# A change to a kernel

A Trainium2 kernel in raw Bass. Each change is traced through the code before it is run; then its result is given, and at the end why.

## The inputs

From the reference program:

~~~python
kernel_name = 'mk_conv_attn_hybrid_d2_conv_nchw512_r4_2ff3ba'
~~~

The reference program's inputs, by name, type and shape:

~~~text
x: float32 [16, 128, 32, 32]
L0_conv_width: float32 []
L0_conv_damp: float32 []
L1_attn_W_q: float32 [128, 128]
L1_attn_W_k: float32 [128, 128]
L1_attn_W_v: float32 [128, 128]
L1_attn_W_out: float32 [128, 128]
L1_ffn_gfc1_w: float32 [128, 128]
L1_ffn_gfc1_b: float32 [128]
L1_ffn_gfc2_w: float32 [8, 128]
L1_ffn_gfc2_b: float32 [8]
L1_ffn_W1: float32 [512, 128]
L1_ffn_b1: float32 [512]
L1_ffn_W2: float32 [128, 512]
L1_ffn_b2: float32 [128]
L1_ffn_ln_g: float32 [128]
L1_ffn_ln_b: float32 [128]
L1_ffn_tv_W1: float32 [8, 512, 128]
L1_ffn_tv_b1: float32 [8, 512]
L1_ffn_tv_W2: float32 [8, 128, 512]
L1_ffn_tv_b2: float32 [8, 128]
L1_ffn_tv_ln_g: float32 [8, 128]
L1_ffn_tv_ln_b: float32 [8, 128]
~~~

## The kernel

This version passes the check below. Parts that the changes do not touch are left out, as marked.

~~~python
from contextlib import ExitStack
import numpy as np
import concourse.bass as bass
from concourse import mybir
F32 = mybir.dt.float32
F16 = mybir.dt.float16
BF16 = mybir.dt.bfloat16
ALU = mybir.AluOpType
ACT = mybir.ActivationFunctionType
AX = mybir.AxisListType
B, C, T = 16, 128, 1024
P = 128
TILES = T // P
NT = B * TILES
HALF = 4
NHALF = NT // HALF
NH, DH = 8, 16
VW = DH + 1
NP = NH // 2
F, E = 512, 8
FC = F // P
SCOPE = 63
WS = 32.0
# ... lines 24 to 28 left out
FO = F // FI
DO = C // FI
BW = F * C // P
# ... lines 32 to 47 stand in the diff
                    ("hidden_2", 0), ("hidden_hi_2", 0), ("finish", 3)]
FFN_VECTOR_ORDER = [("copy_b1", 0), ("stats", 2), ("hidden_lo_0", 1), ("hidden_lo_2", 1), ("add_up", 3),
# ... lines 50 to 52 left out
def before(stage, other):
    names = [name for name, _ in TENSOR_ORDER]
    skew = dict(TENSOR_ORDER)
    return skew[other] - skew[stage] + (0 if names.index(other) < names.index(stage) else 1)
# ... lines 57 to 91 left out
def build(nc, d):
    top = ExitStack()
    with top:
        def sb(ctx, name, shape, dt=F32):
            return ctx.enter_context(nc.sbuf_tensor(name, shape, dt))
        def sem(name):
            return top.enter_context(nc.semaphore(name))
        kc = sb(top, "consts", [P, NCONST])
        identb = sb(top, "ident_bf16", [P, P], BF16)
        identh = sb(top, "ident_f16", [P, P], F16)
        ident_ws = sb(top, "ident_f16_scaled", [P, P], F16)
        maskb = sb(top, "mask_bf16", [P, P], BF16)
# ... lines 104 to 110 left out
        gf1b = sb(top, "gate1_b", [P, 1])
# ... lines 112 to 115 left out
        t9b1 = sb(top, "tv_b1_and_b1", [E + 1, F])
        t9b2 = sb(top, "tv_b2_and_b2", [E + 1, C])
        lng = sb(top, "ln_gain_rows", [P, C])
        lnb = sb(top, "ln_bias_col", [P, 1])
# ... lines 120 to 127 stand in the diff
        def kcol(name, rows=P):
            return kc[0:rows, COL[name][0]:COL[name][1]]
        s_const = sem("const_loaded")
        s_scal = sem("scalars_loaded")
        s_wts = sem("square_weights_loaded")
        s_small = sem("small_weights_loaded")
        NSMALL = 16 * (1 + 8 + 2 + E)
        s_inv = sem("inverse_ready")
# ... lines 136 to 138 left out
        ones_set = sem("ones_set")
# ... lines 140 to 145 left out
        base_placed = sem("base_rows_placed")
        rows_cleared = sem("base_rows_cleared")
        s_dch = sem("setup_vector_chain")
        s_ach = sem("setup_scalar_chain")
        s_pch = sem("setup_tensor_chain")
        s_gch = sem("setup_gpsimd_chain")
        early = ExitStack()
        with ExitStack() as su:
# ... lines 154 to 160 stand in the diff
            l9b = sb(early, "ln_b_rows", [E + 1, C])
            bw = sb(early, "base_ffn_weights", [P, 2, BW])
            bwh = sb(early, "base_ffn_hi", [P, 2, BW], F16)
            bwl = sb(early, "base_ffn_lo", [P, 2, BW], F16)
# ... lines 165 to 172 left out
            pa = su.enter_context(nc.psum_tensor("setup_psum", [P, 8, 512], F32))
            SQ = ["L1_attn_W_q", "L1_attn_W_k", "L1_attn_W_v", "L1_attn_W_out", "L1_ffn_gfc1_w"]
            with nc.Block() as block:
                @block.sync
                def _(sp):
# ... lines 178 to 241 left out
                def _(pool):
                    pool.wait_ge(s_dch, 5)
                    nc.gpsimd.tensor_tensor(v[:, 4:5], v[:, 14:15], kc[:, COL["mhalf"][0]:COL["mhalf"][0] + 1], ALU.pow)\
# ... lines 245 to 251 stand in the diff
                    nc.gpsimd.memset(w2s[:, :], 0.0).then_inc(rows_cleared, 1)
                @block.scalar
                def _(act):
                    act.wait_ge(s_dch, 3)
                    nc.scalar.activation(v[:, 9:10], v[:, 2:3], ACT.Exp, scale=-0.5).then_inc(s_ach, 1)
                    act.wait_ge(s_base, 32)
                    nc.scalar.activation(bwh[:, :, :], bw[:, :, :], ACT.Copy, scale=WS).then_inc(s_bhi, 1)
                @block.tensor
                def _(pe):
# ... lines 261 to 264 left out
                    for i in range(5):
                        last = nc.tensor.transpose(pa[:, 2 + i // 4, (i % 4) * 128:(i % 4) * 128 + 128], wsq[:, i, :],
# ... lines 267 to 275 left out
        with early, ExitStack() as pa_:
            xh = sb(pa_, "x_hi", [P, 2, HALF * P], F16)
            xl = sb(pa_, "x_lo", [P, 2, HALF * P], F16)
            eq = sb(pa_, "exp_qk", [P, 4, 2 * C])
            rq = sb(pa_, "relu_qk", [P, 4, 2 * C])
            qk = sb(pa_, "qk_f32", [P, 4, 2 * C])
# ... lines 282 to 292 stand in the diff
            gjunk = sb(pa_, "gate_hidden", [P, P])
            tvs = sb(pa_, "tv_share", [P, 2, TVW])
            p_in = pa_.enter_context(nc.psum_tensor("p_in", [P, 2, 512], F32))
            p_m1 = pa_.enter_context(nc.psum_tensor("p_m1", [P, 512], F32))
            p_a = pa_.enter_context(nc.psum_tensor("p_a", [P, NH * P], F32))
            p_o = pa_.enter_context(nc.psum_tensor("p_o", [P, 512], F32))
            p_s = pa_.enter_context(nc.psum_tensor("p_s", [P, 512], F32))
            p_m2 = pa_.enter_context(nc.psum_tensor("p_m2", [P, 512], F32))
# ... lines 301 to 342 stand in the diff
                        sp.wait_ge(xl_ready, TILES // 2 * b + 2 * (hf + 1))
                        sp.dma_start(xf[:, hf, :], d["x"][bass.ds((b + 1) * P, P), hf * HALF * P:(hf + 1) * HALF * P])\
# ... lines 345 to 358 stand in the diff
                        tv_rows(b + 1)
                    def tv_rows(b):
                        for i, src in enumerate((d["L1_ffn_tv_W1"].rearrange("e (i o) d -> (e i) (o d)", i=FI),
                                                 d["L1_ffn_tv_W2"].rearrange("e (i o) f -> (e i) (o f)", i=FI))):
                            sp.dma_start(tvs[:, i, :], src[:, bass.ds(b * TVW, TVW)]).then_inc(tv_loaded, 16)
                    def store(b, t):
# ... lines 365 to 375 left out
                    for dst, tvn, base in ((l9g, "tv_ln_g", "ln_g"), (l9b, "tv_ln_b", "ln_b"),
                                           (t9b1, "tv_b1", "b1"), (t9b2, "tv_b2", "b2")):
                        sp.dma_start(dst[0:E, :], d["L1_ffn_" + tvn]).then_inc(s_small, 16)
                        sp.dma_start(dst[E:E + 1, :], d["L1_ffn_" + base].unsqueeze(0)).then_inc(s_small, 16)
                    sp.dma_start(gf1b[:, :], d["L1_ffn_gfc1_b"].unsqueeze(1)).then_inc(s_small, 16)
                    sp.dma_start(gf2b[:, :], d["L1_ffn_gfc2_b"].unsqueeze(1)).then_inc(s_small, 16)
# ... lines 382 to 392 stand in the diff
                            .then_inc(base_stored, 16)
                    sp.wait_ge(base_stored, 32)
                    sp.wait_ge(rows_cleared, 1)
                    for i, rows in enumerate((w1s, w2s)):
                        for part in range(2):
# ... lines 398 to 419 stand in the diff
                                    at_least(pe, s_, cap(n - before(stage, other) + 1))
                        else:
                            for s_ in uses[previous]:
                                pe.wait_ge(s_, n - before(stage, previous) + 1)
                    def conv(b, t):
# ... lines 425 to 430 left out
                        o, cols = p_m1[:, 2 * P:3 * P], slice(j * P, (j + 1) * P)
# ... lines 432 to 434 left out
                    def project(b, t):
# ... lines 436 to 443 left out
                        cols = slice(j * P, (j + 1) * P)
                        mm(p_in[:, t % 2, 0:3 * C], xh[:, hf, cols], wh[:, C:4 * C], start=True, stop=False)
                        mm(p_in[:, t % 2, 0:3 * C], xh[:, hf, cols], wl[:, C:4 * C], start=False, stop=False)
                        mm(p_in[:, t % 2, 0:3 * C], xl[:, hf, cols], wh[:, C:4 * C], start=False, stop=True).then_inc(in_done, 1)
                    def state(b, t):
# ... lines 449 to 451 left out
                        pe.wait_ge(lo_ready, n + 1)
                        pe.wait_ge(khi_ready, n + 1)
                        pe.wait_ge(vlo_ready, n + 1)
# ... lines 455 to 486 stand in the diff
                            pe.wait_ge(ahi_ready[eo], n + 1)
                            pe.wait_ge(alo_ready[eo], n + 1)
                        at_least(pe, o_ready, n)
# ... lines 490 to 496 stand in the diff
                            mm(num[:, h, 0:DH], hi, vp[:, t, h, VW:VW + DH], start=False, stop=False,
                               skip_group_check=True)
                            last = mm(num[:, h, :], lo, vp[:, t, h, 0:VW], start=False, stop=True,
                                      skip_group_check=True)
                        if t:
                            for a in range(NP):
                                for part in range(2):
                                    last = mm(p_o[:, 2 * VW * a:2 * VW * (a + 1)], qkT[:, t % 4, 0, a, :],
                                              sp2[:, (t - 1) % 4, part, a, :], start=False, stop=True,
                                              skip_group_check=True)
                        last.then_inc(av_done, 1)
                    def turn_out(b, t):
# ... lines 509 to 511 left out
                        nc.tensor.transpose(p_m2[:, 0:P], o_[:, t % 2, :], ident).then_inc(ot_done, 1)
                    def out_project(b, t):
                        n = TILES * b + t
                        hf, j = t // HALF, t % HALF
                        bank_read("out_project", n)
                        o, cols = p_m1[:, 0:P], slice(j * P, (j + 1) * P)
                        mm(o, xh[:, hf, cols], wh[:, 0:C], start=True, stop=False)
                        mm(o, xh[:, hf, cols], wl[:, 0:C], start=False, stop=False)
# ... lines 520 to 543 stand in the diff
                    pe.wait_ge(vlo_ready, NT)
                    pe.wait_ge(s_small, NSMALL)
                    nc.tensor.transpose(p_in[:, 0, 0:E], g2n[:, :], kc[0:E, COL["ident"][0]:COL["ident"][0] + E])
                    mm(p_in[:, 0, C:2 * C], kcol("lncoef", E + 1), l9g[:, :], start=True, stop=True)
# ... lines 548 to 550 left out
                def _(act):
                    def split_x(b, t):
# ... lines 553 to 559 left out
                        cols = slice(j * P, (j + 2) * P)
                        nc.scalar.activation(xh[:, hf, cols], xf[:, hf, cols], ACT.Copy).then_inc(xh_ready, 1)
                    def tv_hi(b, t):
                        if t:
                            return
                        act.wait_ge(ones_set, 1)
                        act.wait_ge(tv_loaded, 32 * (b + 1))
                        nc.scalar.activation(tv[0][:, :, bass.ds(b * TVW, TVW)], tvs[:, :, :], ACT.Copy, scale=WS)\
                            .then_inc(tv_hi_ready, 1)
                    def read_t1(b, t):
# ... lines 570 to 576 stand in the diff
                        n = TILES * b + t
                        act.wait_ge(rstd1, n + 1)
                        act.wait_ge(in_done, n + 1)
                        at_least(act, av_done, n - TILES + 2)
                        nc.scalar.activation(vp[:, t, :, 0:DH],
                                             p_in[:, t % 2, 2 * C:3 * C].rearrange("p (h i) -> p h i", i=DH),
                                             ACT.Copy, scale=st[:, t % 4, 8:9]).then_inc(vhi_ready, 1)
                    def exp_qk(b, t):
# ... lines 585 to 590 left out
                    def relu_qk(b, t):
# ... lines 592 to 597 left out
                    def copy_out(b, t):
                        n = TILES * b + t
# ... lines 600 to 613 stand in the diff
                            at_least(act, av_done, n - 1)
                            act.wait_ge(sc_done[eo], n + 1)
# ... lines 616 to 638 stand in the diff
                        n = TILES * b + t
                        dve.wait_ge(conv_done, n + 1)
                        nc.vector.bn_stats(st[:, t % 4, 0:6], p_m1[:, 2 * P:3 * P]).then_inc(bn1, 1)
                    def mean_var1(b, t):
                        n = TILES * b + t
                        dve.wait_ge(ones_set, 1)
                        dve.wait_ge(bn1, n + 1)
                        nc.vector.bn_aggr(st[:, t % 4, 6:8], st[:, t % 4, 0:6]).then_inc(mv1, 1)
                    def tv_lo(b, t):
                        if t:
                            return
                        dve.wait_ge(tv_hi_ready, b + 1)
                        cols = bass.ds(b * TVW, TVW)
                        nc.vector.scalar_tensor_tensor(tv[1][:, :, cols], tvs[:, :, :], WS, tv[0][:, :, cols],
                                                       ALU.mult, ALU.subtract).then_inc(tv_split, 1)
                    def eps1(b, t):
# ... lines 655 to 658 left out
                    def eps2(b, t):
# ... lines 660 to 663 left out
                    def v_lo(b, t):
# ... lines 665 to 671 left out
                    def make_qk(b, t):
# ... lines 673 to 676 left out
                        nc.vector.scalar_tensor_tensor(qk[:, t % 4, :], eq[:, t % 4, :], 1.0, rq[:, t % 4, :],
                                                       ALU.min, ALU.add).then_inc(qk_ready, 1)
                    def normalise(b, t):
# ... lines 680 to 697 stand in the diff
                            at_least(dve, av_done, n - 1)
                            dve.wait_ge(ahi_ready[eo], n + 1)
                            cols = slice(eo * 512, (eo + 1) * 512)
                            nc.vector.scalar_tensor_tensor(al[:, t % 2, cols], p_a[:, cols], 0.0, ah[:, t % 2, cols],
                                                           ALU.max, ALU.subtract).then_inc(alo_ready[eo], 1)
                        return stage_
                    def denominator(b, t):
# ... lines 705 to 708 left out
                    def invert(b, t):
# ... lines 710 to 712 left out
                    def divide(b, t):
# ... lines 714 to 719 left out
                    def stats2(b, t):
                        n = TILES * b + t
                        dve.wait_ge(t1_ready, n + 1)
                        nc.vector.bn_stats(st2[:, t % 4, 0:6], yt[:, t, :]).then_inc(bn2, 1)
                    def mean_var2(b, t):
                        n = TILES * b + t
# ... lines 726 to 746 stand in the diff
                    nc.vector.tensor_copy(lnb[:, :], p_in[:, 0, 2 * C:2 * C + 1])
                    dve.wait_ge(g2_ready, 1)
                    nc.vector.tensor_copy(gf2rep[:, :, :], gf2T[:, :].unsqueeze(2).broadcast_to([P, E, FI]))
                @block.gpsimd
                def _(pool):
                    mhalf = kc[:, COL["mhalf"][0]:COL["mhalf"][0] + 1]
                    def rsqrt1(b, t):
# ... lines 754 to 757 left out
                    def rsqrt2(b, t):
                        n = TILES * b + t
# ... lines 760 to 774 stand in the diff
                        pool.wait_ge(khi_ready, n + 1)
                        for w in range(2):
                            src = qk[:, t % 4, w * C:(w + 1) * C].rearrange("p (h i) -> p h i", i=DH)
# ... lines 778 to 797 stand in the diff
                        hf, j = t // HALF, t % HALF
                        cols = slice(j * P, (j + 2) * P)
                        pool.wait_ge(xh_ready, TILES // 2 * b + t // 2 + 1)
# ... lines 801 to 808 stand in the diff
            gsum = sb(pb, "gate_hidden_batch_sums", [P, B])
            gbf = sb(pb, "gate_blocks_f32", [P, B, FI])
            gbh = sb(pb, "gate_blocks_hi", [P, B, FI], F16)
# ... lines 812 to 829 left out
            ps = pb.enter_context(nc.psum_tensor("psb", [P, 8, 512], F32))
# ... lines 831 to 843 left out
            def at_least(eng, s, value):
                if not isinstance(value, int) or value > 0:
                    eng.wait_ge(s, value)
# ... lines 847 to 936 left out
                        def stage_(g, pair, h):
                            q, bl = NQ * g + HB * pair + h, 2 * pair + h // 2
                            at_least(pe, h_ready[c], q)
                            at_least(pe, hhi_ready[c], q)
                            w = [x[:, bass.ds(bl * F + c * P, P)] for x in wm1]
                            z = [x[:, bass.ds(q * HALF * P, HALF * P)] for x in (zh, zl)]
                            mm(ps[:, c, :], w[0], z[0], start=True, stop=False)
                            mm(ps[:, c, :], w[0], z[1], start=False, stop=False)
                            mm(ps[:, c, :], w[1], z[0], start=False, stop=True).then_inc(up_done[c], 1)
                        return stage_
                    def down(j):
                        def stage_(g, pair, h):
                            q, hf, bb = NQ * g + HB * pair + h, h % 2, h // 2
                            o = ps[:, 4 + hf, j * P:(j + 1) * P]
                            cols = slice(j * P, (j + 1) * P)
                            if j == 0:
                                if hf == 0:
                                    pe.wait_ge(w2_copied, GB * g + 2 * pair + bb + 1)
                                at_least(pe, n_ready, q - 1)
                            mm(o, zh[:, bass.ds(q * HALF * P + j * P, P)], ident_ws[:, :], start=True, stop=False)
                            mm(o, zl[:, bass.ds(q * HALF * P + j * P, P)], ident_ws[:, :], start=False, stop=False)
                            mm(o, ohb[:, bb, :], b2s[:, :], start=False, stop=False)
                            for c in range(FC):
                                if j == 0:
                                    pe.wait_ge(hlo_ready[c], q + 1)
                                hi, lo = hh[:, hf, c, cols], hl[:, hf, c, cols]
                                mm(o, hi, w2b[:, bb, 0, c, :], start=False, stop=False)
                                mm(o, hi, w2b[:, bb, 1, c, :], start=False, stop=False)
                                last = mm(o, lo, w2b[:, bb, 0, c, :], start=False, stop=(c == FC - 1))
                            if j == HALF - 1:
                                last.then_inc(f2_done, 1)
# ... lines 968 to 998 left out
                        def stage_(g, pair, h):
                            q = NQ * g + HB * pair + h
                            if h % 2 == 0:
                                act.wait_ge(b1_ready, GB * g + 2 * pair + h // 2 + 1)
                            at_least(act, hlo_ready[c], q)
                            act.wait_ge(up_done[c], q + 1)
                            nc.scalar.activation(hf_[:, c, :], ps[:, c, :], ACT.Relu, bias=b1s[:, h // 2, c:c + 1],
                                                 scale=1.0 / WS).then_inc(h_ready[c], 1)
                        return stage_
                    def hidden_hi(c):
                        def stage_(g, pair, h):
                            q = NQ * g + HB * pair + h
                            if h % 2 == 0:
                                act.wait_ge(b1_ready, GB * g + 2 * pair + h // 2 + 1)
                            at_least(act, f2_done, q - 1)
                            act.wait_ge(up_done[c], q + 1)
                            nc.scalar.activation(hh[:, h % 2, c, :], ps[:, c, :], ACT.Relu,
                                                 bias=b1s[:, h // 2, c:c + 1], scale=1.0 / WS).then_inc(hhi_ready[c], 1)
# ... lines 1017 to 1087 left out
                        def stage_(g, pair, h):
                            q = NQ * g + HB * pair + h
                            at_least(dve, f2_done, q - 1)
                            dve.wait_ge(h_ready[c], q + 1)
                            nc.vector.tensor_copy(hh[:, h % 2, c, :], hf_[:, c, :]).then_inc(hhi_ready[c], 1)
                        return stage_
                    def hidden_lo(c):
                        def stage_(g, pair, h):
                            q = NQ * g + HB * pair + h
                            dve.wait_ge(h_ready[c], q + 1)
                            dve.wait_ge(hhi_ready[c], q + 1)
                            nc.vector.tensor_tensor(hl[:, h % 2, c, :], hf_[:, c, :], hh[:, h % 2, c, :], ALU.subtract)\
                                .then_inc(hlo_ready[c], 1)
# ... lines 1101 to 1182 left out
~~~

## The check

Each version is built for the chip and then run in the instruction-level simulator with its race detector on. The run must end, and the outputs must be finite and agree with the reference within bounds. A version can fail by a data race, a semaphore race, a deadlock, NaN or inf, wrong values, a read of memory that it has not written, or a refusal by the build. The simulator fills memory that was never written with NaN and refuses most reads of bytes that still belong to an earlier tile. The race detector takes semaphore waits and drains, with what follows from them, as order. Queue order serves between TensorE's matmuls and transposes, except in the row-tile case below; on another engine it does not order a compute instruction's write after an earlier compute instruction's read, whatever the distance. It also counts as data races, when nothing orders them, two engines on one PSUM bank and 32-partition quadrant, reads included; two matmuls from different row tiles of one tiling mode into one bank and quadrant; and two Pool instructions in which different Q7 cores both read or both write the same 16 partitions, the cores being counted from each operand's start partition. A wait on an engine's compute instruction covers its earlier compute instructions. Most reads of SBUF or PSUM bytes last written under another tensor's name are refused, padding included.

## Change 1, to the kernel above

~~~diff
--- before.py
+++ after.py
@@ -32,16 +32,15 @@
 TVW = FO * C // B
 EPS = 1e-5
 BIG = -1.0e30
-TENSOR_ORDER = [("conv", 0), ("project", 0), ("turn_out", 5), ("gate", 8), ("values", 4), ("turn_z", 7),
-                ("state", 2), ("out_project", 5), ("scores", 2)]
-SCALAR_ORDER = [("split_x", 0), ("relu_qk", 1), ("exp_qk", 1), ("read_t1", 6), ("v_hi", 1), ("z_hi", 8),
-                ("tv_hi", 0), ("q_hi", 1), ("scores_hi_0", 3), ("scores_hi_1", 3), ("copy_out", 5), ("gate_relu", 8)]
-VECTOR_ORDER = [("denominator", 5), ("read_state", 3), ("invert", 5), ("make_qk", 1), ("divide", 5), ("v_lo", 2),
-                ("z_lo", 8), ("stats1", 0), ("stats2", 6), ("mean_var1", 0), ("mean_var2", 6), ("eps1", 0),
-                ("normalise", 7), ("tv_lo", 0), ("scores_lo_0", 3), ("scores_lo_1", 3), ("eps2", 6)]
-GPSIMD_ORDER = [("qk_lo", 2), ("state_lo", 4), ("split_x", 0), ("rsqrt2", 7), ("state_hi", 3), ("k_hi", 1),
-                ("rsqrt1", 0)]
-SYNC_ORDER = [("turn", 2), ("load_x", 3), ("load_tv", 3), ("store", 7)]
+TENSOR_ORDER = [("conv", 0), ("scores_1", 3), ("gate", 11), ("state", 2), ("out_project", 6), ("project", 0),
+                ("turn_out", 5), ("scores_0", 3), ("values", 4)]
+SCALAR_ORDER = [("split_x", 0), ("state_hi", 3), ("exp_qk", 1), ("relu_qk", 1), ("tv_hi", 0), ("read_t1", 7),
+                ("z_hi", 10), ("scores_hi_0", 4), ("copy_out", 6), ("scores_hi_1", 3), ("gate_relu", 11), ("v_hi", 1)]
+VECTOR_ORDER = [("make_qk", 1), ("denominator", 5), ("mean_var2", 8), ("stats1", 0), ("invert", 5), ("eps2", 8),
+                ("mean_var1", 0), ("normalise", 9), ("eps1", 0), ("divide", 5), ("tv_lo", 0), ("scores_lo_0", 4),
+                ("v_lo", 1), ("scores_lo_1", 3), ("state_lo", 2), ("stats2", 7)]
+GPSIMD_ORDER = [("split_x", 0), ("qk_lo", 2), ("z_lo", 10), ("k_hi", 1), ("rsqrt2", 8), ("rsqrt1", 0), ("q_hi", 1)]
+SYNC_ORDER = [("turn", 2), ("turn_z", 10), ("load_x", 3), ("load_tv", 3), ("store", 8)]
 FFN_TENSOR_ORDER = [("up_0", 0), ("up_3", 0), ("up_1", 0), ("down_0", 1), ("down_1", 1), ("down_2", 1),
                     ("down_3", 1), ("up_2", 0), ("turn", 3)]
 FFN_SCALAR_ORDER = [("hidden_3", 0), ("hidden_1", 0), ("hidden_hi_0", 0), ("hidden_0", 0), ("normalise", 2),
@@ -120,8 +119,8 @@
         tv = [sb(top, f"tv_{s}", [P, 2, FO * C], F16) for s in ("hi", "lo")]
         w1s = sb(top, "W1_hi_lo_rows", [P, FO * C], F16)
         w2s = sb(top, "W2_hi_lo_rows", [P, DO * F], F16)
-        zh = sb(top, "zT_hi", [P, NT * P], F16)
-        zl = sb(top, "zT_lo", [P, NT * P], F16)
+        zz = sb(top, "zT_hi_lo", [P, 2, NT * P], F16)
+        zh, zl = zz[:, 0, :], zz[:, 1, :]
         ghs = sb(top, "gate_hidden_sums", [P, NT])
         cas = kc[:, COL["cas"][0]:COL["cas"][1]]
         ident = kc[:, COL["ident"][0]:COL["ident"][1]]
@@ -154,7 +153,6 @@
             xf = sb(early, "x_f32", [P, 2, HALF * P])
             pk = sb(early, "qk_parts", [P, 4, 2, NH, 4 * DH], F16)
             vp = sb(early, "v_parts", [P, 8, NH, 2 * DH + 1], F16)
-            sone = sb(early, "state_ones", [P, NP, 2 * VW])
             yt = sb(early, "t1", [P, TILES, C])
             g2n = sb(early, "gate2_rows", [E, C])
             l9g = sb(early, "ln_g_rows", [E + 1, C])
@@ -245,7 +243,6 @@
                         .then_inc(s_gch, 1)
                     for pair in range(TILES // 2):
                         nc.gpsimd.memset(yt[:, 2 * pair, 0:1], 0.0).then_inc(t1_stored[pair], 16)
-                    nc.gpsimd.memset(sone[:, :, :], 1.0)
                     nc.gpsimd.memset(pk[:, :, :, :, :], 0.0)
                     nc.gpsimd.memset(vp[:, :, :, DH:DH + 1], VS).then_inc(ones_set, 1)
                     nc.gpsimd.memset(w1s[:, :], 0.0)
@@ -282,11 +279,11 @@
             qkT = sb(pa_, "qkT_parts", [P, 4, 2, NP, P], F16)
             ah = sb(pa_, "scores_hi", [P, 2, NH * P], F16)
             al = sb(pa_, "scores_lo", [P, 2, NH * P], F16)
-            sm = sb(pa_, "state_f32", [P, 2, NP, 2 * VW])
             sp2 = sb(pa_, "state_parts", [P, 4, 2, NP, 2 * VW], F16)
             o_ = sb(pa_, "attn_out", [P, 2, C])
             oT = sb(pa_, "attn_outT", [P, 2, C])
             z_ = sb(pa_, "z", [P, 2, C])
+            zp = sb(pa_, "z_parts", [P, 4, 2, C], F16)
             st = sb(pa_, "stats1", [P, 4, 16])
             st2 = sb(pa_, "stats2", [P, 4, 16])
             dn = sb(pa_, "denominators", [P, 2, 2, NH])
@@ -301,42 +298,43 @@
             num = p_o[:, 0:NH * VW].rearrange("p (h w) -> p h w", w=VW)
             sbank = p_s[:, 0:NP * 2 * VW].rearrange("p (a w) -> p a w", w=2 * VW)
             (xh_ready, xl_ready, conv_done, in_done, bn1, mv1, ve1, rstd1, vhi_ready, exp_ready, relu_ready, vlo_ready,
-             qk_ready, qhi_ready, khi_ready, lo_ready, su_done, sm_ready, sh_ready, sp_ready,
+             qk_ready, qhi_ready, khi_ready, lo_ready, su_done, state_cleared, sh_ready, sp_ready,
              av_done, den1, den2, o_ready, ot_done, oT_ready, wo_done,
-             t1_ready, bn2, mv2, ve2, rstd2, z_ready, zt_done, zhi_ready, zlo_ready, gt_done, gate_ready) = [
+             t1_ready, bn2, mv2, ve2, rstd2, z_ready, zhi_ready, zlo_ready, gt_done, gate_ready) = [
                 sem(s) for s in (
                     "xh_ready xl_ready conv_done in_done bn1 mv1 ve1 rstd1 vhi_ready exp_ready relu_ready vlo_ready "
-                    "qk_ready qhi_ready khi_ready lo_ready su_done sm_ready sh_ready sp_ready "
+                    "qk_ready qhi_ready khi_ready lo_ready su_done state_cleared sh_ready sp_ready "
                     "av_done den1 den2 o_ready ot_done oT_ready wo_done "
-                    "t1_ready bn2 mv2 ve2 rstd2 z_ready zt_done zhi_ready zlo_ready gt_done gate_ready").split()]
+                    "t1_ready bn2 mv2 ve2 rstd2 z_ready zhi_ready zlo_ready gt_done gate_ready").split()]
             sc_done, ahi_ready, alo_ready = [[sem(f"{name}_{eo}") for eo in range(2)] for name in
                                              ("sc_done", "ahi_ready", "alo_ready")]
-            qk_turned = [sem(f"qk_turned_{i}") for i in range(4)]
+            qk_turned, z_turned = [[sem(f"{s}_{i}") for i in range(4)] for s in ("qk_turned", "z_turned")]
             tv_loaded, tv_hi_ready, tv_split = sem("tv_loaded"), sem("tv_hi_ready"), sem("tv_split")
             def at_least(eng, s, value):
                 if not isinstance(value, int) or value > 0:
                     eng.wait_ge(s, value)
-            def batch(stages, b, old=True, new=True):
+            def batch(stages, b):
                 for slot in range(TILES):
                     for k, stage_ in stages:
-                        t = slot - k
-                        if t >= 0 and new:
-                            stage_(b, t)
-                        elif t < 0 and old:
-                            stage_(b - 1, t + TILES)
+                        d, t = divmod(slot - k, TILES)
+                        if isinstance(b, int) and not 0 <= b + d < B:
+                            continue
+                        stage_(b + d, t)
             def run(eng, order, stages):
                 stages = [(skew, stages[name]) for name, skew in order]
-                batch(stages, 0, old=False)
-                with eng.Fori(1, B) as b:
+                for b in range(2):
                     batch(stages, b)
-                batch(stages, B, new=False)
+                with eng.Fori(2, B) as b:
+                    batch(stages, b)
+                for b in range(B, B + 2):
+                    batch(stages, b)
             def cap(n):
                 return min(n, NT) if isinstance(n, int) else n
             with nc.Block() as block:
                 @block.sync
                 def _(sp):
                     def load_x(b, t):
-                        if t % HALF:
+                        if t % HALF or isinstance(b, int) and b + 1 == B:
                             return
                         hf = t // HALF
                         sp.wait_ge(ones_set, 1)
@@ -345,14 +343,23 @@
                             .then_inc(x_loaded[hf], 16)
                     def turn(b, t):
                         n = TILES * b + t
-                        parts = n + 1 if isinstance(n, int) else sp.to_reg(n + 1)
+                        parts, used = (n + 1, n - 3) if isinstance(n, int) else (sp.to_reg(n + 1), sp.to_reg(n - 3))
                         sp.wait_ge(ones_set, 1)
                         sp.wait_ge(lo_ready, parts)
+                        at_least(sp, av_done, used)
                         sp.dma_start_transpose(qkT[:, t % 4, :, :, :].rearrange("p w a c -> p (w a) c"),
                                                pk[:, t % 4, :, :, :].rearrange("p w h c -> p (w h c)"))\
                             .then_inc(qk_turned[t % 4], 16)
+                    def turn_z(b, t):
+                        n = TILES * b + t
+                        parts = n + 1 if isinstance(n, int) else sp.to_reg(n + 1)
+                        sp.wait_ge(ones_set, 1)
+                        sp.wait_ge(zlo_ready, parts)
+                        sp.dma_start_transpose(zz[:, :, bass.ds(n * P, P)],
+                                               zp[:, t % 4, :, :].rearrange("p w c -> p (w c)"))\
+                            .then_inc(z_turned[t % 4], 16)
                     def load_tv(b, t):
-                        if t != 1:
+                        if t != 1 or isinstance(b, int) and b + 1 == B:
                             return
                         sp.wait_ge(ones_set, 1)
                         sp.wait_ge(tv_split, b + 1)
@@ -382,11 +389,9 @@
                     for e in range(E):
                         sp.dma_start(gf2brep[e * FI:(e + 1) * FI, :],
                                      d["L1_ffn_gfc2_b"][e:e + 1].partition_broadcast(FI)).then_inc(s_small, 16)
-                    stages = [(skew, {"load_x": load_x, "load_tv": load_tv, "store": store, "turn": turn}[name])
-                              for name, skew in SYNC_ORDER]
-                    no_loads = [(skew, {"store": store, "turn": turn}[name])
-                                for name, skew in SYNC_ORDER if not name.startswith("load")]
-                    batch(stages, 0, old=False)
+                    stages = {"load_x": load_x, "load_tv": load_tv, "store": store, "turn": turn, "turn_z": turn_z}
+                    stages = [(skew, stages[name]) for name, skew in SYNC_ORDER]
+                    batch(stages, 0)
                     for part, (done, src) in enumerate(((s_bhi, bwh), (s_blo, bwl))):
                         sp.wait_ge(done, 1)
                         sp.dma_start(d["base_parts"][part].rearrange("i p w -> p i w"), src[:, :, :])\
@@ -398,22 +403,23 @@
                             sp.dma_start(rows[part * FI:(part + 1) * FI, :],
                                          d["base_parts"][part, i].rearrange("(a r) w -> a (r w)", a=FI))\
                                 .then_inc(base_placed, 16)
-                    with sp.Fori(1, B - 1) as b:
+                    batch(stages, 1)
+                    with sp.Fori(2, B - 1) as b:
                         batch(stages, b)
-                    batch(no_loads, B - 1)
-                    batch(no_loads, B, new=False)
+                    for b in range(B - 1, B + 2):
+                        batch(stages, b)
                     for pair in range(TILES // 2):
                         sp.wait_ge(t1_stored[pair], 16 * (B + 1))
                 @block.tensor
                 def _(pe):
                     mm = nc.tensor.matmul
-                    banks = [{"conv": (bn1,), "out_project": (t1_ready,), "gate": (gate_ready,)},
-                             {"turn_out": (oT_ready,), "turn_z": (zhi_ready, zlo_ready)}]
+                    banks = [{"conv": (bn1,), "out_project": (t1_ready,)},
+                             {"turn_out": (oT_ready,), "gate": (gate_ready,)}]
                     def bank_read(stage, n):
                         uses = [u for u in banks if stage in u][0]
                         order = [name for name, _ in TENSOR_ORDER if name in uses]
                         previous = order[order.index(stage) - 1]
-                        assert TILES - dict(TENSOR_ORDER)[stage] - before(stage, previous) + 1 > 0
+                        assert 2 * TILES - dict(TENSOR_ORDER)[stage] - before(stage, previous) + 1 > 0
                         if isinstance(n, int):
                             for other, read in uses.items():
                                 for s_ in read:
@@ -455,32 +461,32 @@
                         pe.wait_ge(vhi_ready, n + 1)
                         if n == 0 if isinstance(n, int) else False:
                             pe.wait_ge(ones_set, 1)
-                        at_least(pe, sm_ready, (TILES - 1) * b + t)
-                        for a in range(NP):
-                            kk = pk[:, t % 4, 1, 2 * a:2 * a + 2, :].rearrange("p h c -> p (h c)")
-                            mm(sbank[:, a, :], kk, vp[:, t, 2 * a:2 * a + 2, 0:VW],
-                               start=(t == 0 and a == 0), stop=False, skip_group_check=True)
-                            last = mm(sbank[:, a, :].rearrange("p (h w) -> p h w", w=VW)[:, :, 0:DH], kk,
-                                      vp[:, t, 2 * a:2 * a + 2, VW:VW + DH],
-                                      start=False, stop=True, skip_group_check=True)
+                        at_least(pe, sp_ready, (TILES - 1) * b + t)
+                        for h in range(NH):
+                            e, kk = h % 2, pk[:, t % 4, 1, h, :]
+                            o = sbank[64 * e:64 * e + 64, h // 2, e * VW:(e + 1) * VW]
+                            mm(o, kk, vp[:, t, h, 0:VW], start=(t == 0 and h < 2), stop=False, skip_group_check=True)
+                        for h in range(NH):
+                            e, kk = h % 2, pk[:, t % 4, 1, h, :]
+                            o = sbank[64 * e:64 * e + 64, h // 2, e * VW:e * VW + DH]
+                            last = mm(o, kk, vp[:, t, h, VW:VW + DH], start=False, stop=True, skip_group_check=True)
                         last.then_inc(su_done, 1)
-                    def scores(b, t):
-                        n = TILES * b + t
-                        for eo in range(2):
-                            at_least(pe, ahi_ready[eo], n)
-                            at_least(pe, alo_ready[eo], n)
-                            mm(p_a[:, eo * 512:(eo + 1) * 512], identb[:, :],
-                               maskb[:, :].unsqueeze(1).broadcast_to([P, NP, P]),
+                    def scores(i):
+                        def stage_(b, t):
+                            n = TILES * b + t
+                            at_least(pe, ahi_ready[i], n)
+                            at_least(pe, alo_ready[i], n)
+                            bank = p_a[:, i * 512:(i + 1) * 512]
+                            mm(bank, identb[:, :], maskb[:, :].unsqueeze(1).broadcast_to([P, NP, P]),
                                start=True, stop=False, skip_group_check=True)
-                        pe.wait_ge(qk_turned[t % 4], 32 * b + 16 * (t // 4 + 1))
-                        for a in range(NP):
-                            for eo in range(2):
-                                r, c0 = 64 * eo, eo * 512 + a * P
-                                last = mm(p_a[:, c0:c0 + P],
+                            pe.wait_ge(qk_turned[t % 4], 32 * b + 16 * (t // 4 + 1))
+                            for h in range(4 * i, 4 * i + 4):
+                                r, a = 64 * (h % 2), h // 2
+                                last = mm(bank[:, (h % 4) * P:(h % 4 + 1) * P],
                                           qkT[r:r + 64, t % 4, 1, a, :], qkT[r:r + 64, t % 4, 0, a, :],
                                           start=False, stop=True, skip_group_check=True)
-                                if a == NP - 1:
-                                    last.then_inc(sc_done[eo], 1)
+                            last.then_inc(sc_done[i], 1)
+                        return stage_
                     def values(b, t):
                         n = TILES * b + t
                         for eo in range(2):
@@ -490,7 +496,7 @@
                         if t:
                             pe.wait_ge(sp_ready, (TILES - 1) * b + t)
                         for h in range(NH):
-                            c0 = (h % 2) * 512 + (h // 2) * P
+                            c0 = h * P
                             hi, lo = ah[:, t % 2, c0:c0 + P], al[:, t % 2, c0:c0 + P]
                             mm(num[:, h, :], hi, vp[:, t, h, 0:VW], start=(h == 0), stop=False,
                                skip_group_check=True)
@@ -520,24 +526,19 @@
                         mm(o, xl[:, hf, cols], wh[:, 0:C], start=False, stop=False)
                         pe.wait_ge(oT_ready, n + 1)
                         mm(o, oT[:, t % 2, :], woT[:, :], start=False, stop=True).then_inc(wo_done, 1)
-                    def turn_z(b, t):
-                        n = TILES * b + t
-                        pe.wait_ge(z_ready, n + 1)
-                        bank_read("turn_z", n)
-                        nc.tensor.transpose(p_m2[:, P:2 * P], z_[:, t % 2, :], ident).then_inc(zt_done, 1)
                     def gate(b, t):
                         n = TILES * b + t
-                        pe.wait_ge(zhi_ready, n + 1)
-                        pe.wait_ge(zlo_ready, n + 1)
+                        pe.wait_ge(z_turned[t % 4], 32 * b + 16 * (t // 4 + 1))
                         bank_read("gate", n)
-                        g = p_m1[:, P:2 * P]
+                        g = p_m2[:, P:2 * P]
                         hi, lo = zh[:, bass.ds(n * P, P)], zl[:, bass.ds(n * P, P)]
                         mm(g, gfh[:, :], hi, start=True, stop=False)
                         mm(g, gfl[:, :], hi, start=False, stop=False)
                         mm(g, gfh[:, :], lo, start=False, stop=True).then_inc(gt_done, 1)
                     pe.wait_ge(ones_set, 1)
+                    pe.wait_ge(state_cleared, 1)
                     run(pe, TENSOR_ORDER, {"conv": conv, "project": project, "state": state,
-                        "scores": scores, "values": values, "turn_out": turn_out, "out_project": out_project, "turn_z": turn_z,
+                        "scores_0": scores(0), "scores_1": scores(1), "values": values, "turn_out": turn_out, "out_project": out_project,
                         "gate": gate})
                     pe.wait_ge(exp_ready, NT)
                     pe.wait_ge(relu_ready, NT)
@@ -570,7 +571,7 @@
                         n = TILES * b + t
                         if t % 2 == 0:
                             act.wait_ge(t1_stored[t // 2], 16 * (b + 1))
-                        at_least(act, z_ready, n - 2)
+                        at_least(act, z_ready, n - 4)
                         act.wait_ge(wo_done, n + 1)
                         nc.scalar.activation(yt[:, t, :], p_m1[:, 0:P], ACT.Copy, scale=1.0 / WSI).then_inc(t1_ready, 1)
                     def v_hi(b, t):
@@ -600,14 +601,6 @@
                         act.wait_ge(ot_done, n + 1)
                         at_least(act, wo_done, n - 1)
                         nc.scalar.activation(oT[:, t % 2, :], p_m2[:, 0:P], ACT.Copy).then_inc(oT_ready, 1)
-                    def q_hi(b, t):
-                        n = TILES * b + t
-                        act.wait_ge(qk_ready, n + 1)
-                        at_least(act, av_done, n - 3)
-                        src = qk[:, t % 4, 0:C].rearrange("p (h i) -> p h i", i=DH)
-                        dst = pk[:, t % 4, 0, :, :].rearrange("p h (a b i) -> p h a b i", a=2, b=2)[:, :, :, 0, :]
-                        nc.scalar.activation(dst, src.unsqueeze(2).broadcast_to([P, NH, 2, DH]), ACT.Copy)\
-                            .then_inc(qhi_ready, 1)
                     def scores_hi(eo):
                         def stage_(b, t):
                             n = TILES * b + t
@@ -616,23 +609,31 @@
                             cols = slice(eo * 512, (eo + 1) * 512)
                             nc.scalar.activation(ah[:, t % 2, cols], p_a[:, cols], ACT.Relu).then_inc(ahi_ready[eo], 1)
                         return stage_
+                    def state_hi(b, t):
+                        if t == TILES - 1:
+                            return
+                        m = (TILES - 1) * b + t
+                        act.wait_ge(su_done, m + 1)
+                        at_least(act, av_done, TILES * b + t - 2)
+                        nc.scalar.activation(sp2[:, t % 4, 0, :, :], sbank, ACT.Copy).then_inc(sh_ready, 1)
                     def z_hi(b, t):
                         n = TILES * b + t
-                        act.wait_ge(ones_set, 1)
-                        act.wait_ge(zt_done, n + 1)
-                        nc.scalar.activation(zh[:, bass.ds(n * P, P)], p_m2[:, P:2 * P], ACT.Copy).then_inc(zhi_ready, 1)
+                        act.wait_ge(z_ready, n + 1)
+                        if t >= 4 or not (isinstance(b, int) and b == 0):
+                            act.wait_ge(z_turned[t % 4], 32 * b + 16 * (t // 4))
+                        nc.scalar.activation(zp[:, t % 4, 0, :], z_[:, t % 2, :], ACT.Copy).then_inc(zhi_ready, 1)
                     def gate_relu(b, t):
                         n = TILES * b + t
                         if isinstance(n, int) and n == 0:
                             act.wait_ge(s_small, NSMALL)
                         act.wait_ge(ones_set, 1)
                         act.wait_ge(gt_done, n + 1)
-                        nc.scalar.activation(gjunk[:, :], p_m1[:, P:2 * P], ACT.Relu, bias=gf1b[:, 0:1], scale=1.0 / WS,
+                        nc.scalar.activation(gjunk[:, :], p_m2[:, P:2 * P], ACT.Relu, bias=gf1b[:, 0:1], scale=1.0 / WS,
                                              accum_out=ghs[:, bass.ds(n, 1)]).then_inc(gate_ready, 1)
                     run(act, SCALAR_ORDER, {"tv_hi": tv_hi, "split_x": split_x, "read_t1": read_t1, "v_hi": v_hi,
-                        "exp_qk": exp_qk, "relu_qk": relu_qk, "q_hi": q_hi,
+                        "exp_qk": exp_qk, "relu_qk": relu_qk,
                         "scores_hi_0": scores_hi(0), "scores_hi_1": scores_hi(1),
-                        "copy_out": copy_out, "z_hi": z_hi, "gate_relu": gate_relu})
+                        "copy_out": copy_out, "z_hi": z_hi, "state_hi": state_hi, "gate_relu": gate_relu})
                 @block.vector
                 def _(dve):
                     def stats1(b, t):
@@ -680,18 +681,16 @@
                         n = TILES * b + t
                         dve.wait_ge(mv2, n + 1)
                         dve.wait_ge(rstd2, n + 1)
-                        at_least(dve, zt_done, n - 1)
+                        at_least(dve, zlo_ready, n - 1)
                         nc.vector.tensor_scalar(z_[:, t % 2, :], yt[:, t, :], st2[:, t % 4, 6:7], st2[:, t % 4, 8:9],
                                                 ALU.subtract, ALU.mult).then_inc(z_ready, 1)
-                    def read_state(b, t):
+                    def state_lo(b, t):
                         if t == TILES - 1:
                             return
                         m = (TILES - 1) * b + t
-                        dve.wait_ge(su_done, m + 1)
-                        at_least(dve, sp_ready, m if t == 0 else m - 1)
-                        nc.vector.tensor_tensor(sm[:, t % 2, :, :], sbank,
-                                                kcol("blk").unsqueeze(1).broadcast_to([P, NP, 2 * VW]), ALU.mult)\
-                            .then_inc(sm_ready, 1)
+                        dve.wait_ge(sh_ready, m + 1)
+                        nc.vector.tensor_tensor(sp2[:, t % 4, 1, :, :], sbank, sp2[:, t % 4, 0, :, :], ALU.subtract)\
+                            .then_inc(sp_ready, 1)
                     def scores_lo(eo):
                         def stage_(b, t):
                             n = TILES * b + t
@@ -726,21 +725,15 @@
                         dve.wait_ge(ones_set, 1)
                         dve.wait_ge(bn2, n + 1)
                         nc.vector.bn_aggr(st2[:, t % 4, 6:8], st2[:, t % 4, 0:6]).then_inc(mv2, 1)
-                    def z_lo(b, t):
-                        n = TILES * b + t
-                        dve.wait_ge(zhi_ready, n + 1)
-                        cols = bass.ds(n * P, P)
-                        nc.vector.tensor_tensor(zl[:, cols], p_m2[:, P:2 * P], zh[:, cols], ALU.subtract)\
-                            .then_inc(zlo_ready, 1)
+                    nc.vector.memset(p_s[:, :], 0.0).then_inc(state_cleared, 1)
                     dve.wait_ge(s_bhi, 1)
                     nc.vector.scalar_tensor_tensor(bwl[:, :, :], bw[:, :, :], WS, bwh[:, :, :], ALU.mult, ALU.subtract)\
                         .then_inc(s_blo, 1)
                     run(dve, VECTOR_ORDER, {"tv_lo": tv_lo, "stats1": stats1, "mean_var1": mean_var1, "v_lo": v_lo,
-                        "make_qk": make_qk, "normalise": normalise, "read_state": read_state,
+                        "make_qk": make_qk, "normalise": normalise, "state_lo": state_lo,
                         "scores_lo_0": scores_lo(0), "scores_lo_1": scores_lo(1), "denominator": denominator,
                         "invert": invert, "divide": divide,
-                        "stats2": stats2, "mean_var2": mean_var2, "eps1": eps1, "eps2": eps2,
-                        "z_lo": z_lo})
+                        "stats2": stats2, "mean_var2": mean_var2, "eps1": eps1, "eps2": eps2})
                     dve.wait_ge(ln_done, 1)
                     nc.vector.tensor_copy(gf2T[:, :], p_in[:, 0, 0:E]).then_inc(g2_ready, 1)
                     nc.vector.tensor_copy(lng[:, :], p_in[:, 0, C:2 * C])
@@ -760,15 +753,20 @@
                         s = st2[:, t % 4, :]
                         pool.wait_ge(ve2, n + 1)
                         nc.gpsimd.tensor_tensor(s[:, 8:9], s[:, 9:10], mhalf, ALU.pow).then_inc(rstd2, 1)
-                    def k_hi(b, t):
-                        n = TILES * b + t
-                        made, used = (n + 1, n - 3) if isinstance(n, int) else (pool.to_reg(n + 1), pool.to_reg(n - 3))
-                        pool.wait_ge(ones_set, 1)
-                        pool.wait_ge(qk_ready, made)
-                        at_least(pool, av_done, used)
-                        src = qk[:, t % 4, C:2 * C].rearrange("p (h i) -> p h i", i=DH)
-                        dst = pk[:, t % 4, 1, :, 0:2 * DH].rearrange("p h (b i) -> p h b i", b=2)
-                        nc.gpsimd.tensor_copy(dst, src.unsqueeze(2).broadcast_to([P, NH, 2, DH])).then_inc(khi_ready, 1)
+                    def qk_hi(w, done):
+                        def stage_(b, t):
+                            n = TILES * b + t
+                            made, used = (n + 1, n - 3) if isinstance(n, int) else (pool.to_reg(n + 1),
+                                                                                    pool.to_reg(n - 3))
+                            pool.wait_ge(ones_set, 1)
+                            pool.wait_ge(qk_ready, made)
+                            for i in range(2):
+                                at_least(pool, sc_done[i], used)
+                            src = qk[:, t % 4, w * C:(w + 1) * C].rearrange("p (h i) -> p h i", i=DH)
+                            dst = pk[:, t % 4, w, :, :].rearrange("p h (a b i) -> p h a b i", a=2, b=2)
+                            dst = dst[:, :, :, 0, :] if w == 0 else dst[:, :, 0, :, :]
+                            nc.gpsimd.tensor_copy(dst, src.unsqueeze(2).broadcast_to([P, NH, 2, DH])).then_inc(done, 1)
+                        return stage_
                     def qk_lo(b, t):
                         n = TILES * b + t
                         pool.wait_ge(qhi_ready, n + 1)
@@ -778,20 +776,11 @@
                             lo = pk[:, t % 4, w, :, (1 + w) * DH:(2 + w) * DH]
                             last = nc.gpsimd.tensor_tensor(lo, src, pk[:, t % 4, w, :, 0:DH], ALU.subtract)
                         last.then_inc(lo_ready, 1)
-                    def state_hi(b, t):
-                        if t == TILES - 1:
-                            return
-                        m = (TILES - 1) * b + t
-                        pool.wait_ge(sm_ready, m + 1)
-                        at_least(pool, av_done, TILES * b + t - 2)
-                        nc.gpsimd.tensor_tensor(sp2[:, t % 4, 0, :, :], sm[:, t % 2, :, :], sone[:, :, :], ALU.mult)\
-                            .then_inc(sh_ready, 1)
-                    def state_lo(b, t):
-                        if t == TILES - 1:
-                            return
-                        pool.wait_ge(sh_ready, (TILES - 1) * b + t + 1)
-                        nc.gpsimd.tensor_tensor(sp2[:, t % 4, 1, :, :], sm[:, t % 2, :, :], sp2[:, t % 4, 0, :, :],
-                                                ALU.subtract).then_inc(sp_ready, 1)
+                    def z_lo(b, t):
+                        n = TILES * b + t
+                        pool.wait_ge(zhi_ready, n + 1)
+                        nc.gpsimd.tensor_tensor(zp[:, t % 4, 1, :], z_[:, t % 2, :], zp[:, t % 4, 0, :], ALU.subtract)\
+                            .then_inc(zlo_ready, 1)
                     def split_x(b, t):
                         if t % 2:
                             return
@@ -801,8 +790,8 @@
                         nc.gpsimd.tensor_tensor(xl[:, hf, cols], xf[:, hf, cols], xh[:, hf, cols], ALU.subtract)\
                             .then_inc(xl_ready, 1)
                     run(pool, GPSIMD_ORDER, {"rsqrt1": rsqrt1, "qk_lo": qk_lo,
-                        "state_hi": state_hi, "state_lo": state_lo, "split_x": split_x,
-                        "rsqrt2": rsqrt2, "k_hi": k_hi})
+                        "split_x": split_x,
+                        "rsqrt2": rsqrt2, "q_hi": qk_hi(0, qhi_ready), "k_hi": qk_hi(1, khi_ready), "z_lo": z_lo})
         with ExitStack() as pb:
             grep = sb(pb, "gate_by_row", [P, B])
             g9 = sb(pb, "gate_and_one", [E + 1, B])
~~~

### Trace

1. Hunks in order.
- Orders: `scores` splits into `scores_1`, `scores_0` (skew 3); `turn_z` moves to the sync queue (skew 10); `state_hi` to ScalarE, `state_lo` to VectorE, `z_lo` and `q_hi` to GpSimd; skews reach 11.
- `zh`, `zl` become views of `zz` [128, 2, 16384] fp16.
- `sone`, its memset and `sm` go; `zp` [128, 4, 2, 128] fp16 is added.
- Semaphores: `sm_ready`, `zt_done` go; `state_cleared`, `z_turned[0..3]` come.
- `batch` uses `divmod`; `run` unrolls b = 0, 1, loops 2..15, unrolls 16, 17.
- Sync: `load_x`/`load_tv` guards; `turn` waits on `av_done`; new transposing DMA `turn_z`, `zp` to `zz`.
- `banks`: `gate` moves from `p_m1` to `p_m2`.
- `state`: per-head matmuls into 64-partition halves of `sbank` in `p_s`; waits on `sp_ready`.
- `scores(i)`: bank i of `p_a` holds heads 4i..4i+3; `values` uses `c0 = h * P`.
- `gate` waits on `z_turned`; TensorE waits on `state_cleared`.
- ScalarE: `read_t1` wait becomes `n - 4`; `state_hi`, `z_hi`, `gate_relu` change.
- VectorE: `normalise` waits on `zlo_ready`; `state_lo`; memset of `p_s`.
- GpSimd: `qk_hi(w, done)` waits on `sc_done`; `z_lo`.

2. `batch`. For `gate`, skew 11: slot 0 gives `divmod(-11, 8) = (-2, 5)`, slot 3 gives (-1, 0). At b = 0 every slot is skipped; b = 1 runs batch 0, t = 0..4 in slots 3..7; b = 2 runs batch 0, t = 5..7 in slots 0..2; b = 17 runs batch 15, t = 5..7. Inside `Fori(2, B)`, b + d is at least 0 and at most 15. Each tile n = 0..127 is visited once per stage.

3. Sync loop. `Fori(2, B - 1)` covers b = 2..14. `load_x` has skew 3, so it sees batch b or b - 1, at most 14, and loads batch 15 at most. Batch 15 appears only with integer b, where `b + 1 == B` returns. The x reads stay in bounds.

4. `p_a` layout, old code. The passing loop has `r, c0 = 64 * eo, eo * 512 + a * P`. Bank 0 (columns 0..511) received only matmuls whose operands start at partition 0; bank 1 only those starting at partition 64. Each bank saw one row tile of the 64-row mode.

5. `p_a` layout, new code. `bank = p_a[:, i * 512:(i + 1) * 512]` is 512 fp32, one 2 KiB bank. The loop runs `r, a = 64 * (h % 2), h // 2`. The first stage reached is `scores_1` at slot 3, b = 0, t = 0, with i = 1:
- h = 4: r = 0, a = 2, output `bank[:, 0:128]`
- h = 5: r = 64, a = 2, output `bank[:, 128:256]`
- h = 6: r = 0, a = 3, output `bank[:, 256:384]`
- h = 7: r = 64, a = 3, output `bank[:, 384:512]`

Both operands are `qkT[r:r + 64, ...]`: K = 64, with 128 stationary columns, so each output covers partitions 0..127, all four quadrants.

6. Are h = 4 and h = 5 different row tiles, and is anything between them? The Trainium skill, page "TensorE: Matmul & The Clock Gate", states that the row position of a tile follows the partition where `lhsT` and `rhs` start, and that matmuls in distinct row groups run concurrently. So h = 4 is row tile 0 and h = 5 row tile 64, both in the 64-row mode. The loop body holds only `mm(...)`; the waits on `ahi_ready[i]`, `alo_ready[i]` and `qk_turned` all come before h = 4, and `last.then_inc(sc_done[i], 1)` comes after h = 7. The Trainium skill, page "PSUM — Partial Sum Buffer", states that different row tiles cannot use one bank at the same time and that software must synchronise them; disjoint columns do not help. The check withholds queue order across row tiles and counts this pair as a data race. It occurs on every schedule and for every tile.

7. Is that point reached? `scores_1` for n = 0 skips both `at_least(..., 0)` and waits `qk_turned[0] >= 16`. `turn` for n = 0 needs `lo_ready >= 1`, with `used = -3` skipped. `qk_lo` n = 0 runs in GpSimd slot 2, after `k_hi` and `q_hi` in slot 1, which need `qk_ready >= 1` from `make_qk` in VectorE slot 1. `rsqrt1` n = 1 stands before `q_hi` n = 0 and needs `conv` n = 1 and, in VectorE order, `make_qk` n = 0. TensorE slot 2 runs `state` n = 0, waiting on `vlo_ready >= 1` (VectorE slot 1). Slot 3 runs `conv` n = 3, then `scores_1`. No printed wait closes a cycle on this path; some waits of `conv` and `project` are left out.

8. `state`, met earlier at slot 2. `kk = pk[:, t % 4, 1, h, :]` is [128, 64], the moving operand [128, 17], the output 64 partitions from 0 or 64. K = 128, so these are column tiles on disjoint quadrants, not row tiles. With `start=(t == 0 and h < 2)`, h = 0 clears the bits on quadrants 0, 1 and h = 1 on quadrants 2, 3; h = 2..7 write other columns with bits clear and overwrite; the second loop adds. The off-diagonal blocks are never written by TensorE and keep the zeros of `nc.vector.memset(p_s[:, :], 0.0)`, ordered by `pe.wait_ge(state_cleared, 1)`.

9. Readers of `p_s`. `state_hi` waits `su_done >= m + 1`; `state_lo` waits `sh_ready >= m + 1`; the next `state` waits `sp_ready >= 7b + t`, which is m for its own index, meaning `state_lo` of m - 1 is done. The three engines take the bank in turn. On VectorE, `state_lo` of t sits in slot t + 2 and `state_hi` in ScalarE slot t + 3 at the head of the slot; TensorE `state` t + 1 in slot t + 3 follows `scores_1` t, whose `alo_ready[1] >= n` came from `scores_lo_1` earlier in VectorE slot t + 2. That chain resolves.

10. `zp` and `zz`. `z_hi` t = 4, b = 0 waits `z_turned[0] >= 16`; t = 0, b = 1 waits 32; both equal the previous transposing read of that slot. `gate` waits `32b + 16(t // 4 + 1)`, its own DMA. `normalise` waits `zlo_ready >= n - 1`, covering both readers of `z_` slot n - 2, since `z_lo` waited on `zhi_ready`. Both transposes issue from the sync queue, one stream. Whether the builder accepts the strided 3-D destination `zz[:, :, ds]`, the Trainium skill does not say; dtype, SBUF destination and 256-byte offsets meet the listed constraints.

11. `pk` reuse. `qk_hi` waits `sc_done[i] >= n - 3`: scores of n - 4 follow both its `turn` and, in TensorE order, `state` n - 4. `turn` now carries `av_done >= n - 3` for the `qkT` slot. `read_t1` overwrites `yt[:, t, :]` after `normalise` n - 8, which `z_ready >= n - 4` covers. Space shrinks by `sone` and `sm` and grows by 2 KiB per partition for `zp`.

12. Weighing. The row-tile conflict of steps 5 and 6 is certain, printed in full, and met at TensorE slot 3 of the first batch, before any `turn_z` or `gate`. A build refusal, over the `turn_z` destination or registers in the loop with b - 2, is possible but no printed line forces it. A deadlock through left-out waits is less likely still. The run should stop with a data race on bank 1 of `p_a` between the matmuls for h = 4 and h = 5.

Verdict before the run: it fails with a data race (chance of passing: 4 in 100).

### Result

The version failed with a data race.

~~~text
PsumBankConflict: PSUM bank conflict (core 0): PE WRITE(p_a) and the earlier PE WRITE(p_a) both use PSUM bank 4, partitions 0-31, and nothing orders them: the earlier instruction is PE instruction #48 and engine PE is only synchronized with PE instructions through #24. PSUM collision: two Tensor Engine matmuls from different row tiles (stationary operands at SBUF partitions 0 and 64, tiling mode 64x128) write the same PSUM bank quadrant (partitions 0-127 and 0-127) without ordering. The PE array runs different row tiles of one tiling mode concurrently; on trn2 this is NRT error 1004 (PSUM_COLLISION) at 4 or more fp32 columns per matmul and silently wrong sums at 1-2 columns.
Prior Instruction I-727 :  PE Matmult wait:S[qk_turned_0]>=16 out=[dt.float32@p_a_set+512:[[1024, 128], [1, 128]]] in=[dt.float16@qkT_parts_set+256:[[4096, 64], [1, 128]], dt.float16@qkT_parts_set+768:[[4096, 64], [1, 128]]] start_tensor_calc=False stop_tensor_calc=True tile_size=(64, 128) tile_position=(0, 0) 
Current Instruction I-728 :  PE Matmult out=[dt.float32@p_a_set+640:[[1024, 128], [1, 128]]] in=[dt.float16@qkT_parts_set+262400:[[4096, 64], [1, 128]], dt.float16@qkT_parts_set+262912:[[4096, 64], [1, 128]]] start_tensor_calc=False stop_tensor_calc=True tile_size=(64, 128) tile_position=(64, 0) 
~~~

## Trying a fix

Steps 5 and 6 found it: I-727 is `scores_1` head 4 (`p_a`+512, operands at partition 0), I-728 head 5 (+640, partition 64), both in bank 4. Here the 64-row matmuls of each bank are to come from one row tile, so parity selects heads in `scores`; `values` must follow.

~~~diff
--- before.py
+++ after.py
@@ -481,7 +481,7 @@
                                start=True, stop=False, skip_group_check=True)
                             pe.wait_ge(qk_turned[t % 4], 32 * b + 16 * (t // 4 + 1))
-                            for h in range(4 * i, 4 * i + 4):
+                            for h in range(i, NH, 2):
                                 r, a = 64 * (h % 2), h // 2
-                                last = mm(bank[:, (h % 4) * P:(h % 4 + 1) * P],
+                                last = mm(bank[:, a * P:(a + 1) * P],
                                           qkT[r:r + 64, t % 4, 1, a, :], qkT[r:r + 64, t % 4, 0, a, :],
                                           start=False, stop=True, skip_group_check=True)
@@ -497,5 +497,5 @@
                             pe.wait_ge(sp_ready, (TILES - 1) * b + t)
                         for h in range(NH):
-                            c0 = h * P
+                            c0 = (h % 2) * 512 + (h // 2) * P
                             hi, lo = ah[:, t % 2, c0:c0 + P], al[:, t % 2, c0:c0 + P]
                             mm(num[:, h, :], hi, vp[:, t, h, 0:VW], start=(h == 0), stop=False,
~~~

`scores_0` now issues heads 0, 2, 4, 6 from partition 0 and `scores_1` heads 1, 3, 5, 7 from partition 64, so no bank sees two row tiles. `values` finds each head at the matching columns and already waits for both halves. Counts, waits and space stay as they were. The run had stopped before the first `turn_z` and `gate`, so a fault in those, in the loop from 2, or in a left-out wait against the new skews could still show; the printed waits look sound. Chance of passing: 80 in 100.

The patched version passed the check.

The run confirms the cure: in either bank the 64-row matmuls now start at one partition, with no wait added. "no bank sees two row tiles" holds for those matmuls only; the mask matmul on `identb[:, :]`, with K = 128, writes both banks too. The patch gives up the grouping of heads 4i..4i+3 and keeps the split into `scores_0` and `scores_1`. The patched version was not run on a chip.

## Why change 1 failed

The rule is in the Trainium skill, page "PSUM — Partial Sum Buffer": different row tiles may not use one bank at the same time, and software has to synchronise them. Before the change the bank followed the row tile, `r, c0 = 64 * eo, eo * 512 + a * P`; that split was the only protection of these lines. A chip would be harmed: that page reports error 1004 at 4 or more fp32 columns per matmul, and these write 128 (not run).

The trace in hindsight. Steps 5 and 6 decided it. The trace's "bank 1 of `p_a`" is the message's PSUM bank 4, after two banks of `p_in` and one of `p_m1`. Two wordings are false as written, and neither touches the verdict. Step 4's "bank 1 only those starting at partition 64" holds for the 64-row matmuls alone: the mask matmul on `identb[:, :]`, which starts at partition 0, also writes that bank. Step 9 puts `state_hi` at the head of the ScalarE slot, but `SCALAR_ORDER` lists `split_x` before it.

Step 7 left open the left-out waits of `conv` and `project`; the failing run reached the conflict, so no deadlock came earlier, and the patched version ran to its end. Step 10's doubt over the destination `zz[:, :, ds]` and step 12's over registers are settled: the failing version had already built. The trace named no second fault, and none showed. The accesses of steps 10 and 11 that lay beyond the stop ran in the patched version and passed the check.

To carry over. When a change regroups matmul outputs over PSUM banks, list for each bank the start partition of every K < 128 operand pair; two start partitions of one tiling mode writing one bank and quadrant need a wait or an explicit drain between them, or separate banks.
